# A change to a kernel

A Trainium2 kernel in Tile for eight cores. Each change is traced through the code before it is run; then its result is given, and at the end why.

## The inputs

From the reference program:

~~~python
kernel_name = 'mk_metaformer_d1_conv_nchw384_r2_8828d5'
~~~

The reference program's inputs, by name, type and shape, before any split over the cores:

~~~text
x: bfloat16 [1, 192, 128, 128]
L0_conv_spatial_interaction: bfloat16 [1, 1, 128, 128]
L0_conv_ln_w: bfloat16 [192]
L0_conv_ln_b: bfloat16 [192]
L0_conv_w_qkv: bfloat16 [576, 192]
L0_conv_w_dw: bfloat16 [576, 1, 3, 3]
L0_conv_w_proj: bfloat16 [192, 192]
L0_conv_temperature: bfloat16 [8, 1, 1]
L0_ffn_gate_w: bfloat16 [192, 4]
L0_ffn_gate_b: bfloat16 [4]
L0_ffn_w1: bfloat16 [4, 192, 768]
L0_ffn_b1: bfloat16 [4, 768]
L0_ffn_w2: bfloat16 [4, 768, 192]
L0_ffn_b2: bfloat16 [4, 192]
~~~

## The kernel

This version passes the check below.

~~~python
import ml_dtypes
import numpy as np
import concourse.bass as bass
import concourse.tile as tile
from concourse import mybir
F32 = mybir.dt.float32
BF = mybir.dt.bfloat16
ALU = mybir.AluOpType
ACT = mybir.ActivationFunctionType
AX = mybir.AxisListType
GROUPS = [list(range(8))]
C = 192
W = 128
ROWS = 16
NT = 16
PW = 130
COMBOS = [(0, 0), (1, 0), (1, 1), (2, 1)]
def input_shard_spec():
    return {"L0_conv_spatial_interaction": (None, None, ("core_a", "core_b", "hbm"), None)}
def _const_table():
    p = np.arange(128)
    cols = {}
    lo = np.zeros((128, 193), np.float32)
    hi = np.zeros((128, 193), np.float32)
    lo[p, p] = 1.0
    lo[:, 192] = 1.0
    hi[0:64, 192] = 1.0
    hi[np.arange(64), 128 + np.arange(64)] = 1.0
    ig = np.stack([lo, hi], 1)
    cols["m64"] = (p[:, None] % 64 == np.arange(64)[None, :]).astype(np.float32)
    hm = (p[:, None] // 24) == np.arange(4)[None, :]
    cols["hm"] = hm.astype(np.float32)
    dm = np.zeros((128, 96), np.float32)
    dm[np.arange(96), np.arange(96)] = 1.0
    cols["dm"] = dm
    cols["b2m"] = ((p[:, None] // 4) == np.arange(4)[None, :]).astype(np.float32)
    cols["tri"] = np.broadcast_to((np.arange(4)[None, :] < np.arange(4)[:, None]).astype(np.float32).reshape(1, 16), (128, 16))
    for n_, (g, h) in enumerate(COMBOS):
        ch = 64 * g + p % 64
        col = np.arange(96)
        cols[f"sq{n_}"] = (ch[:, None] == 96 * h + col[None, :]).astype(np.float32)
        cols[f"sk{n_}"] = ((ch[:, None] // 96 == h) & ((ch[:, None] % 96) // 24 == col[None, :] // 24)).astype(np.float32)
    for g in range(3):
        cols[f"m24{g}"] = ((64 * g + p % 64)[:, None] % 24 == np.arange(24)[None, :]).astype(np.float32)
    off, o, parts = {}, 0, []
    for k, v in cols.items():
        off[k] = (o, o + v.shape[1])
        o += v.shape[1]
        parts.append(v)
    return np.concatenate(parts, 1).astype(ml_dtypes.bfloat16), off, ig.astype(ml_dtypes.bfloat16)
def kernel(tc: tile.TileContext, ins: dict, outs: list) -> None:
    nc = tc.nc
    out = outs[0]
    x = ins["x"]
    s_in = ins["L0_conv_spatial_interaction"]
    lnw, lnb = ins["L0_conv_ln_w"], ins["L0_conv_ln_b"]
    wqkv, wdw, wproj = ins["L0_conv_w_qkv"], ins["L0_conv_w_dw"], ins["L0_conv_w_proj"]
    temp = ins["L0_conv_temperature"]
    gw, gb = ins["L0_ffn_gate_w"], ins["L0_ffn_gate_b"]
    w1, b1, w2, b2 = ins["L0_ffn_w1"], ins["L0_ffn_b1"], ins["L0_ffn_w2"], ins["L0_ffn_b2"]
    table_np, off, ig_np = _const_table()
    table = nc.inline_tensor(table_np, name="const_table")
    igt = nc.inline_tensor(ig_np, name="ident_table")
    hmask_np = np.ones((8, 2), np.float32)
    hmask_np[0, 0] = 0.0
    hmask_np[7, 1] = 0.0
    hmask_t = nc.inline_tensor(hmask_np, name="halo_mask")
    pid = nc.sync.partition_id()
    V, S, G, T, SY = nc.vector, nc.scalar, nc.gpsimd, nc.tensor, nc.sync
    PEng = mybir.EngineType.PE
    with (
        tc.sbuf_pool(name="const", bufs=1) as cp_,
        tc.sbuf_pool(name="work", bufs=1) as wk,
        tc.manual_schedule(engines={PEng}),
    ):
        pa_cm = tc.sbuf_pool(name="phA", bufs=1)
        pha = pa_cm.__enter__()
        x2 = x[0]
        xa = wk.tile([128, 18, W], BF, name="xa")
        xb = wk.tile([128, 18, W], BF, name="xb")
        wq = pha.tile([128, 5, C], BF, name="wq")
        cst = cp_.tile([128, table_np.shape[1]], BF, name="cst")
        ig = cp_.tile([128, 2, 197], BF, name="ig")
        iga, igb = ig[:, 0, :], ig[:, 1, :]
        lnc = pha.tile([128, 4], BF, name="lnc")
        wd = cp_.tile([128, 5, 9], BF, name="wd")
        s4 = cp_.tile([128, 2, 512], BF, name="s4")
        top = (pid * 16 + 127) % 128
        bot = (pid * 16 + 16) % 128
        V.memset(xb[64:128].rearrange("p r w -> p (r w)").bitcast(F32), 0.0)
        ones = cp_.tile([128, 512], BF, name="ones")
        V.memset(ones[:], 1.0)
        V.memset(ig[64:128, 1, 193:197], 0.0)
        V.memset(lnc[64:128, 1:4:2], 0.0)
        S.dma_start(out=wq[:, 0:4, :], in_=wqkv[0:512, :].rearrange("(t p) c -> p t c", p=128))
        S.dma_start(out=lnc[:, 0:1], in_=lnw[0:128].rearrange("(p f) -> p f", f=1))
        S.dma_start(out=lnc[0:64, 1:2], in_=lnw[128:192].rearrange("(p f) -> p f", f=1))
        G.dma_start(out=lnc[:, 2:3], in_=lnb[0:128].rearrange("(p f) -> p f", f=1))
        G.dma_start(out=lnc[0:64, 3:4], in_=lnb[128:192].rearrange("(p f) -> p f", f=1))
        G.dma_start(out=cst[:], in_=table[:])
        SY.dma_start(out=ig[:, :, 0:193], in_=igt[:])
        SY.dma_start(out=xa[:, 4:8, :], in_=x2[0:128, bass.ds(pid * 16 + 3, 4), :])
        SY.dma_start(out=xb[0:64, 4:8, :], in_=x2[128:192, bass.ds(pid * 16 + 3, 4), :])
        SY.dma_start(out=xa[:, 1:4, :], in_=x2[0:128, bass.ds(pid * 16, 3), :])
        SY.dma_start(out=xb[0:64, 1:4, :], in_=x2[128:192, bass.ds(pid * 16, 3), :])
        SY.dma_start(out=xa[:, 0:1, :], in_=x2[0:128, bass.ds(top, 1), :])
        SY.dma_start(out=xb[0:64, 0:1, :], in_=x2[128:192, bass.ds(top, 1), :])
        for d in range(2):
            G.dma_start(out=wq[64 * d:64 * d + 64, 4, :], in_=wqkv[512:576, :])
        SY.dma_start(out=xa[:, 8:17, :], in_=x2[0:128, bass.ds(pid * 16 + 7, 9), :])
        SY.dma_start(out=xb[0:64, 8:17, :], in_=x2[128:192, bass.ds(pid * 16 + 7, 9), :])
        SY.dma_start(out=xa[:, 17:18, :], in_=x2[0:128, bass.ds(bot, 1), :])
        SY.dma_start(out=xb[0:64, 17:18, :], in_=x2[128:192, bass.ds(bot, 1), :])
        hmask = cp_.tile([128, 2], F32, name="hmask")
        SY.dma_start(out=hmask[:], in_=hmask_t[bass.ds(pid, 1), :].to_broadcast([128, 2]))
        G.dma_start(out=ig[:, 0, 193:197], in_=gw[0:128, :])
        G.dma_start(out=ig[0:64, 1, 193:197], in_=gw[128:192, :])
        wdf = wdw.rearrange("o a b c -> o (a b c)")
        G.dma_start(out=wd[:, 0:4, :], in_=wdf[0:512, :].rearrange("(t p) k -> p t k", p=128))
        for d in range(2):
            G.dma_start(out=wd[64 * d:64 * d + 64, 4, :], in_=wdf[512:576, :])
        sv = s_in.rearrange("a b (q c r) w -> (a b) q c (r w)", q=2, c=2)
        for c in range(2):
            SY.dma_start(out=s4[64 * c:64 * c + 64, :, :], in_=sv[:, :, c, :].to_broadcast([64, 2, 512]))
        ident = ig[:, 0, 0:128]
        m64 = cst[:, off["m64"][0]:off["m64"][1]]
        hm = cst[0:96, off["hm"][0]:off["hm"][1]]
        dm = cst[0:96, off["dm"][0]:off["dm"][1]]
        tri = cst[:, off["tri"][0]:off["tri"][1]].rearrange("p (i j) -> p i j", j=4)
        col = lambda k: cst[:, off[k][0]:off[k][1]]
        m24 = cst[:, off["m240"][0]:off["m242"][1]].rearrange("p (g j) -> p g j", g=3)
        b2m = cst[:, off["b2m"][0]:off["b2m"][1]]
        wpa = cp_.tile([128, 192], BF, name="wpa")
        wpb = cp_.tile([64, 192], BF, name="wpb")
        SY.dma_start(out=wpa[:], in_=wproj[0:128, :])
        SY.dma_start(out=wpb[:], in_=wproj[128:192, :])
        tmp_b = cp_.tile([96, 2], BF, name="tmp_b")
        tv = temp.rearrange("(f h) a b -> h f (a b)", f=2)
        for h in range(4):
            SY.dma_start(out=tmp_b[24 * h:24 * h + 24, :], in_=tv[h:h + 1, :, 0].to_broadcast([24, 2]))
        gbb = cp_.tile([128, 4], BF, name="gbb")
        SY.dma_start(out=gbb[:], in_=gb[:].partition_broadcast(128))
        w1a = cp_.tile([128, 4, 768], BF, name="w1a")
        w1b = cp_.tile([128, 4, 768], BF, name="w1b")
        w2s = cp_.tile([128, 24, C], BF, name="w2s")
        b1s = cp_.tile([128, 24], BF, name="b1s")
        b2r = cp_.tile([16, C], BF, name="b2r")
        b2bc = cp_.tile([128, 4, C], BF, name="b2bc")
        SY.dma_start(out=w1a[:], in_=w1[:, 0:128, :].rearrange("e c h -> c e h"))
        for d in range(2):
            SY.dma_start(out=w1b[64 * d:64 * d + 64], in_=w1[:, 128:192, :].rearrange("e c h -> c e h"))
        SY.dma_start(out=w2s[:], in_=w2.rearrange("e (m p) d -> p (e m) d", p=128))
        SY.dma_start(out=b1s[:], in_=b1.rearrange("e (m p) -> p (e m)", p=128))
        for i in range(4):
            SY.dma_start(out=b2r[4 * i:4 * i + 4, :], in_=b2[:, :])
        SY.dma_start(out=b2bc[:].rearrange("p e d -> p (e d)"), in_=b2.rearrange("e d -> (e d)").partition_broadcast(128))
        e_c = cp_.tile([128, 4, 4], F32, name="e_c")
        V.memset(e_c[:], float(np.e))
        mhalf = cp_.tile([128, 4], F32, name="mhalf")
        V.memset(mhalf[:], -0.5)
        mone = cp_.tile([128, 4], F32, name="mone")
        V.memset(mone[:], -1.0)
        dum = cp_.tile([128, 1], F32, name="dum")
        S.activation(dum[:], mone[:, 0:1], ACT.Sqrt, scale=-1.0)
        wraw = pha.tile([128, 2, 640], BF, name="wraw")
        lncf = pha.tile([128, 4], F32, name="lncf")
        lm = pha.tile([128, 2, 128], BF, name="lm")
        wbias = cp_.tile([128, 5], F32, name="wbias")
        wqa = cp_.tile([128, 640], BF, name="wqa")
        wqb = cp_.tile([128, 640], BF, name="wqb")
        V.memset(wraw[64:128, 1].bitcast(F32), 0.0)
        V.memset(wqb[64:128].bitcast(F32), 0.0)
        V.tensor_copy(lncf[:, 0:2], lnc[:, 0:2])
        for i in range(2):
            V.tensor_scalar(out=lm[:, i, :], in0=ones[:, 0:128], scalar1=lncf[:, i:i + 1], scalar2=-1.0 / C, op0=ALU.mult, op1=ALU.mult)
        dg = cp_.tile([128, 5, 9, 64], BF, name="dg")
        def mk_diag(t):
            G.tensor_tensor(
                out=dg[:, t], in0=wd[:, t, :].unsqueeze(2).to_broadcast([128, 9, 64]),
                in1=m64.unsqueeze(1).to_broadcast([128, 9, 64]), op=ALU.mult)
        z = [(pha if g < 6 else wk).tile([128, 2, 512], BF, name=f"z{g}") for g in range(9)]
        zt = pha.tile([128, NT, 384], BF, name="zt")
        qk = [(wk if t == 3 else pha).tile([128, 18, PW], BF, name=f"qk{t}") for t in range(5)]
        for t in range(5):
            G.memset(qk[t][:, :, 0:1], 0.0)
            G.memset(qk[t][:, :, PW - 1:PW], 0.0)
        xsa = pha.tile([128, 18, W], BF, name="xsa")
        xsb = pha.tile([128, 18, W], BF, name="xsb")
        pay = pha.tile([96, 2, 49], F32, name="pay")
        n2 = pha.tile([128, 8], F32, name="n2")
        nhl = pha.tile([128, 6, 2], BF, name="nhl")
        k24 = pha.tile([128, 3, 2, 24], BF, name="k24")
        recv = pha.tile([96, 8, 98], F32, name="recv")
        wpt = cp_.tile([96, 2, 197], BF, name="wpt")
        gsum = cp_.tile([128, 4], F32, name="gsum")
        acc = wk.tile([128, NT, 197], F32, name="acc")
        abd = cp_.tile([96, 2, C], BF, name="abd")
        mt = cp_.tile([128, 3, 197], BF, name="mt")
        CH = [(0, 4), (4, 4), (8, 4), (12, 4), (16, 2)]
        a_ = 1.0 + 1e-5
        ps_cm = tc.psum_pool(name="ps", bufs=1)
        ps = ps_cm.__enter__()
        def big(shape, dt=F32):
            return ps.tile(shape, dt, tag="u", bufs=6, name="pbig")
        def sml(shape, dt=F32):
            return ps.tile(shape, dt, tag="y", bufs=2, name="psml")
        with tc.sbuf_pool(name="tmpA", bufs=3) as tp:
            rstds = {}
            def stats(ci):
                r0, nr = CH[ci]
                st = tp.tile([128, 2, 6], F32, name="st", bufs=2)
                var = tp.tile([128, 4, 2], F32, name="var", bufs=2)
                ss = tp.tile([128, 2], F32, name="ss", bufs=2)
                junk = tp.tile([128, C], BF, name="junk", bufs=2)
                for b in range(nr // 2):
                    px = big([128, 2, 193])
                    for i in range(2):
                        r = r0 + 2 * b + i
                        T.matmul(px[:, i, :], lhsT=xa[:, r, :], rhs=iga[:, 0:193], start=True, stop=False)
                        T.matmul(px[:, i, :], lhsT=xb[:, r, :], rhs=igb[:, 0:193], start=False, stop=True)
                    if b == 0:
                        for i in range(2):
                            V.bn_stats(out=st[:, i], in_=px[:, i, 0:192])
                            V.bn_aggr(out=var[:, i, :], in_=st[:, i])
                    else:
                        for i in range(2):
                            S.activation(junk[:], px[:, i, 0:192], ACT.Square, accum_out=ss[:, i:i + 1])
                        V.tensor_scalar(out=var[:, 2:4, 0], in0=px[:, :, 192], scalar1=1.0 / C, scalar2=None, op0=ALU.mult)
                        V.tensor_tensor(out=var[:, 2:4, 1], in0=var[:, 2:4, 0], in1=var[:, 2:4, 0], op=ALU.mult)
                        V.scalar_tensor_tensor(out=var[:, 2:4, 1], in0=ss[:], scalar=1.0 / C, in1=var[:, 2:4, 1], op0=ALU.mult, op1=ALU.subtract)
                rv = tp.tile([128, 4], F32, name="rv", bufs=5)
                rb = tp.tile([128, 4], BF, name="rb", bufs=5)
                V.tensor_scalar(out=rv[:, 0:nr], in0=var[:, 0:nr, 1], scalar1=a_, scalar2=1e-11, op0=ALU.mult, op1=ALU.add)
                S.activation(rv[:, 0:nr], rv[:, 0:nr], ACT.Sqrt)
                with nc.allow_low_precision(reason="bf16 operand of the broadcast matmul"):
                    V.reciprocal(rb[:, 0:nr], rv[:, 0:nr])
                rstds[ci] = rb
            def spread(ci):
                r0, nr = CH[ci]
                n = nr * W
                rb = rstds[ci]
                pr = big([128, 512])
                for i in range(nr):
                    T.matmul(pr[:, 128 * i:128 * i + 128], lhsT=rb[:, i:i + 1].to_broadcast([128, 128]), rhs=ident, start=True, stop=True)
                rs = tp.tile([128, 512], BF, name="rs", bufs=2)
                S.copy(rs[:, 0:n], pr[:, 0:n])
                for xs, xx, en in ((xsa, xa, V), (xsb, xb, G)):
                    en.tensor_tensor(out=xs[:, r0:r0 + nr, :].rearrange("p r w -> p (r w)"),
                                    in0=xx[:, r0:r0 + nr, :].rearrange("p r w -> p (r w)"), in1=rs[:, 0:n], op=ALU.mult)
            def qkv_chunk(t, ci):
                r0, nr = CH[ci]
                n = nr * W
                pq = big([128, 512], F32)
                T.matmul(pq[:, 0:n], lhsT=wqa[:, 128 * t:128 * t + 128], rhs=xsa[:, r0:r0 + nr, :], start=True, stop=False)
                T.matmul(pq[:, 0:n], lhsT=wqb[:, 128 * t:128 * t + 128], rhs=xsb[:, r0:r0 + nr, :], start=False, stop=True)
                if t == 1 or (t == 4 and ci in (1, 3)):
                    V.tensor_scalar(out=qk[t][:, r0:r0 + nr, 1:129], in0=pq[:, 0:n].rearrange("p (r w) -> p r w", w=W),
                                    scalar1=wbias[:, t:t + 1], scalar2=None, op0=ALU.add)
                else:
                    S.activation(qk[t][:, r0:r0 + nr, 1:129], pq[:, 0:n].rearrange("p (r w) -> p r w", w=W),
                                 ACT.Identity, bias=wbias[:, t:t + 1])
                if r0 == 0:
                    (G if t == 4 else V).tensor_scalar(out=qk[t][:, 0, 1:129], in0=qk[t][:, 0, 1:129], scalar1=hmask[:, 0:1], scalar2=None, op0=ALU.mult)
                if r0 == 16:
                    (G if t == 4 else V).tensor_scalar(out=qk[t][:, 17, 1:129], in0=qk[t][:, 17, 1:129], scalar1=hmask[:, 1:2], scalar2=None, op0=ALU.mult)
            def conv(t, which=(0, 1), evac=True):
                steps = [[(0, 0), (1, 0)], [(0, 1), (1, 1)]] if t < 4 else [[(0, 0), (1, 1)]]
                for step in [steps[i] for i in which if i < len(steps)]:
                    pc = {}
                    for r, q in step:
                        pc[r] = big([128, 512], F32)
                    for k in range(9):
                        dy, dx = k // 3, k % 3
                        for r, q in step:
                            for c in range(2):
                                ch = 2 * q + c
                                T.matmul(pc[r][64 * c:64 * c + 64, :], lhsT=dg[64 * r:64 * r + 64, t, k, :],
                                         rhs=qk[t][64 * r:64 * r + 64, 4 * ch + dy:4 * ch + dy + 4, dx:dx + W],
                                         start=(k == 0), stop=(k == 8))
                    if evac:
                        for r, q in step:
                            conv_out(t, r, q, pc[r])
                return pc
            def conv_out(t, r, q, pc, tp=None):
                g = 2 * t + r if t < 4 else 8
                if tp is None:
                    V.tensor_tensor(out=z[g][:, q, :], in0=pc[:], in1=s4[:, q, :], op=ALU.mult)
                else:
                    zc = tp.tile([128, 512], BF, name="zc", bufs=2)
                    S.copy(zc[:], pc[:])
                    G.tensor_tensor(out=z[g][:, q, :], in0=zc[:], in1=s4[:, q, :], op=ALU.mult)
            def w_transpose():
                for half in range(2):
                    K = (128, 64)[half]
                    pw = sml([128, 640], BF)
                    for t in range(5):
                        T.transpose(pw[0:K, 128 * t:128 * t + 128], wq[:, t, 128 * half:128 * half + K], ident)
                    S.copy(wraw[0:K, half, :], pw[0:K])
            def w_centre(o0, o1):
                pm_ = big([128, 512], F32)
                for i in range(2):
                    T.matmul(pm_[:, 0:o1 - o0], lhsT=lm[:, i, :], rhs=wraw[:, i, o0:o1], start=(i == 0), stop=(i == 1))
                for i, dst in enumerate((wqa, wqb)):
                    K = (128, 64)[i]
                    V.scalar_tensor_tensor(out=dst[0:K, o0:o1], in0=wraw[0:K, i, o0:o1], scalar=lncf[0:K, i:i + 1],
                                           in1=pm_[0:K, 0:o1 - o0], op0=ALU.mult, op1=ALU.add)
            def w_bias():
                pb_ = big([128, 512], F32)
                for t in range(5):
                    for i in range(2):
                        T.matmul(pb_[:, t:t + 1], lhsT=wraw[:, i, 128 * t:128 * t + 128], rhs=lnc[:, 2 + i:3 + i],
                                 start=(i == 0), stop=(i == 1))
                V.tensor_copy(wbias[:], pb_[:, 0:5])
            def norm(g):
                sqj = tp.tile([128, 1024], BF, name="sqj", bufs=2)
                S.activation(sqj[:], z[g][:].rearrange("p a b -> p (a b)"), ACT.Square, accum_out=n2[:, g:g + 1])
            def norm_half(g, q, dst):
                sqj = tp.tile([128, 1024], BF, name="sqj", bufs=2)
                S.activation(sqj[:, 0:512], z[g][:, q, :], ACT.Square, accum_out=n2[:, dst:dst + 1])
            warm = big([128, 512], F32)
            for _ in range(8):
                T.matmul(warm[:], lhsT=ones[:, 0:128], rhs=ones[:], start=True, stop=True)
            pm_cm = tc.manual_schedule(engines={PEng, mybir.EngineType.Pool})
            pm_cm.__enter__()
            mk_diag(0)
            mk_diag(1)
            w_transpose()
            stats(1)
            stats(0)
            w_centre(0, 256)
            w_bias()
            stats(2)
            spread(1)
            stats(3)
            spread(0)
            qkv_chunk(0, 1)
            stats(4)
            qkv_chunk(1, 1)
            spread(2)
            qkv_chunk(0, 0)
            qkv_chunk(1, 0)
            spread(3)
            qkv_chunk(0, 2)
            qkv_chunk(1, 2)
            spread(4)
            mk_diag(2)
            mk_diag(3)
            mk_diag(4)
            for ci in range(3, 5):
                qkv_chunk(0, ci)
                qkv_chunk(1, ci)
            pm_cm.__exit__(None, None, None)
            w_centre(256, 640)
            conv(0)
            norm(0)
            norm(1)
            for ci in range(5):
                qkv_chunk(2, ci)
            conv(1)
            ztv = zt[:].rearrange("p (q c j) k -> p q c j k", q=2, c=2)
            for q in range(2):
                for jp in range(2):
                    pt = sml([128, 2, 2, 256], BF)
                    for jj in range(2):
                        for g in range(4):
                            j = 2 * jp + jj
                            T.transpose(pt[:, :, jj, 64 * g:64 * g + 64], z[g][:, q, 128 * j:128 * j + 128], ident)
                    (S.copy if jp else V.tensor_copy)(ztv[:, q, :, 2 * jp:2 * jp + 2, 0:256], pt[:])
                    qkv_chunk(3, 2 * q + jp)
            qkv_chunk(3, 4)
            pre = {}
            def tok_x(k, bs=(0, 1), big=big):
                for b in bs:
                    pre[k, b] = big([128, 2, 197])
                    for i in range(2):
                        r = 4 * k + 2 * b + i + 1
                        T.matmul(pre[k, b][:, i, :], lhsT=xa[:, r, :], rhs=iga, start=(i == 0), stop=False)
                        T.matmul(pre[k, b][:, i, :], lhsT=xb[:, r, :], rhs=igb, start=False, stop=False)
            norm(2)
            norm(3)
            cm_cm = tc.manual_schedule(engines={PEng, mybir.EngineType.DVE, mybir.EngineType.Activation})
            cm_cm.__enter__()
            conv(2, (0,))
            norm_half(4, 0, 4)
            norm_half(5, 0, 5)
            conv(2, (1,))
            for q in range(2):
                pt = sml([128, 2, 4, 128], BF)
                for j in range(4):
                    for g in range(2):
                        T.transpose(pt[:, :, j, 64 * g:64 * g + 64], z[4 + g][:, q, 128 * j:128 * j + 128], ident)
                (V.tensor_copy if q else S.copy)(ztv[:, q, :, :, 256:384], pt[:])
                if q == 0:
                    for h in range(2):
                        pp = big([96, 197])
                        for i, (wp, ig) in enumerate(((wpa, iga), (wpb, igb))):
                            T.matmul(pp[:], lhsT=wp[:, 96 * h:96 * h + 96], rhs=ig[0:(128, 64)[i], :], start=(i == 0), stop=(i == 1))
                        S.copy(wpt[:, h, :], pp[:])
                    pg = big([128, 4])
                    T.matmul(pg[:], lhsT=ones[:, 0:128], rhs=iga[:, 193:197], start=True, stop=False)
                    T.matmul(pg[:], lhsT=ones[:, 0:128], rhs=igb[:, 193:197], start=False, stop=True)
                    V.tensor_copy(gsum[:], pg[:])
                    tok_x(0)
            norm_half(4, 1, 6)
            norm_half(5, 1, 7)
            V.tensor_tensor(out=n2[:, 4:6], in0=n2[:, 4:6], in1=n2[:, 6:8], op=ALU.add)
            V.tensor_copy(nhl[:, :, 0], n2[:, 0:6])
            V.tensor_tensor(out=nhl[:, :, 1], in0=n2[:, 0:6], in1=nhl[:, :, 0], op=ALU.subtract)
            V.tensor_tensor(out=k24[:], in0=m24.unsqueeze(2).to_broadcast([128, 3, 2, 24]),
                            in1=nhl[:, 3:6, :].unsqueeze(3).to_broadcast([128, 3, 2, 24]), op=ALU.mult)
            gr = big([96, 2, 96])
            order = list(range(NT))
            for i, n_ in enumerate(order):
                for h in range(2):
                    T.matmul(gr[:, h, :], lhsT=zt[:, n_, 96 * h:96 * h + 96], rhs=zt[:, n_, 192 + 96 * h:288 + 96 * h],
                             start=(i == 0 and h == 0), stop=(i == NT - 1 and h == 1))
            pn = sml([96, 2, 2, 25])
            for n_, (g, h) in enumerate(COMBOS):
                T.matmul(pn[:, h, :, 0:24], lhsT=col(f"sk{n_}"), rhs=k24[:, g], start=(n_ % 2 == 0), stop=(n_ % 2 == 1))
            for n_, (g, h) in enumerate(COMBOS):
                T.matmul(pn[:, h, :, 24], lhsT=col(f"sq{n_}"), rhs=nhl[:, g, :], start=(n_ % 2 == 0), stop=(n_ % 2 == 1))
            gm = tp.tile([96, 2, 4, 24], F32, name="gm", bufs=1)
            hmb = hm.unsqueeze(2).to_broadcast([96, 4, 24])
            V.tensor_tensor(out=gm[:], in0=gr[:].rearrange("p h (a b) -> p h a b", b=24), in1=hm.unsqueeze(1).unsqueeze(3).to_broadcast([96, 2, 4, 24]), op=ALU.mult)
            V.tensor_reduce(out=pay[:, :, 0:24], in_=gm[:].rearrange("p h a b -> p h b a"), axis=AX.X, op=ALU.add)
            pnl = tp.tile([96, 2, 25], F32, name="pnl", bufs=1)
            S.copy(pnl[:], pn[:, :, 1, :])
            V.tensor_tensor(out=pay[:, :, 24:49], in0=pn[:, :, 0, :], in1=pnl[:], op=ALU.add)
            with tc.collective(replica_groups=GROUPS, shared_outs=[recv[:]], sems=1) as cc:
                (rsem,) = cc.sems
                inc = cc.remote_dma_broadcast_einops(recv[:], pay[:].rearrange("p a b -> p (a b)"), remote_sem=rsem, repeat="R p f -> S p R f")
                cc.wait_inc(rsem, inc, acquire=[recv[:]])
            G.memset(abd[:], 0.0)
            b2blk = cp_.tile([16, 4, C], BF, name="b2blk")
            G.tensor_tensor(
                out=b2blk[:], in0=b2r[:].unsqueeze(1).to_broadcast([16, 4, C]),
                in1=b2m[0:16, :].unsqueeze(2).to_broadcast([16, 4, C]), op=ALU.mult)
            for ci in range(5):
                qkv_chunk(4, ci)
            pc3 = conv(3, (0,), False)
            red = tp.tile([96, 2, 49], F32, name="red", bufs=1)
            rview = recv[:].rearrange("p r (h f) -> p h f r", h=2)
            V.tensor_reduce(out=red[:, :, 24:49], in_=rview[:, :, 24:49, :], axis=AX.X, op=ALU.add)
            rk = tp.tile([96, 2, 25], F32, name="rk", bufs=1)
            V.tensor_scalar(out=rk[:], in0=red[:, :, 24:49], scalar1=1e-24, scalar2=None, op0=ALU.max)
            rks = tp.tile([96, 2, 25], F32, name="rks", bufs=1)
            S.activation(rks[:], rk[:], ACT.Sqrt)
            S.activation(dum[0:96], rks[:, 0, 0:1], ACT.Exp, scale=0.0)
            V.tensor_reduce(out=red[:, :, 0:24], in_=rview[:, :, 0:24, :], axis=AX.X, op=ALU.add)
            V.reciprocal(rk[:], rks[:])
            rq = tp.tile([96, 2], F32, name="rq", bufs=1)
            V.tensor_tensor(out=rq[:], in0=rk[:, :, 24], in1=tmp_b[:], op=ALU.mult)
            lg = tp.tile([96, 2, 24], F32, name="lg", bufs=1)
            for h in range(2):
                V.scalar_tensor_tensor(out=lg[:, h], in0=red[:, h, 0:24], scalar=rq[:, h:h + 1], in1=rk[:, h, 0:24], op0=ALU.mult, op1=ALU.mult)
            mx = tp.tile([96, 2], F32, name="mx", bufs=1)
            V.tensor_reduce(out=mx[:], in_=lg[:], axis=AX.X, op=ALU.max)
            V.tensor_tensor(out=lg[:], in0=lg[:], in1=mx[:].unsqueeze(2).to_broadcast([96, 2, 24]), op=ALU.subtract)
            for r in range(2):
                conv_out(3, r, 0, pc3[r], tp)
            ex = tp.tile([96, 2, 24], F32, name="ex", bufs=1)
            S.activation(ex[:], lg[:], ACT.Exp)
            S.activation(dum[0:96], ex[:, 0, 0:1], ACT.Sqrt)
            sm = tp.tile([96, 2], F32, name="sm", bufs=1)
            V.tensor_reduce(out=sm[:], in_=ex[:], axis=AX.X, op=ALU.add)
            V.reciprocal(sm[:], sm[:])
            for h in range(2):
                V.scalar_tensor_tensor(out=abd[:, h, 96 * h:96 * h + 96].rearrange("p (a b) -> p a b", b=24),
                                       in0=ex[:, h].unsqueeze(1).to_broadcast([96, 4, 24]), scalar=sm[:, h:h + 1],
                                       in1=hmb, op0=ALU.mult, op1=ALU.mult)
            pc4 = conv(4, (0,), False)
            conv_out(4, 0, 0, pc4[0])
            for g in range(3):
                pm = (big if g == 0 else sml)([128, 197])
                hs = {0: (0,), 1: (0, 1), 2: (1,)}[g]
                for h in hs:
                    for d in range(2):
                        T.matmul(pm[64 * d:64 * d + 64, :], lhsT=abd[:, h, 64 * g:64 * g + 64], rhs=wpt[:, h, :],
                                 start=(h == hs[0]), stop=(h == hs[-1]))
                V.tensor_copy(mt[:, g, :], pm[:])
            conv_out(4, 1, 1, pc4[1], tp)
        mv = wk.tile([128, NT, 2], F32, name="mv")
        gt = wk.tile([128, NT, 4], F32, name="gt")
        xta = wk.tile([128, NT, 128], BF, name="xta")
        xtb = wk.tile([128, NT, 128], BF, name="xtb")
        pa_cm.__exit__(None, None, None)
        with (
            tc.sbuf_pool(name="tmpB", bufs=3, reuse_waits="tile") as tp,
            tc.sbuf_pool(name="hp", bufs=3, reuse_waits="tile") as hp,
            tc.sbuf_pool(name="rcv", bufs=1) as rcv,
        ):
            rec = rcv.tile([96, 16 * 8 * 256], BF, name="rec")
            xns, gbfs = {}, {}
            def tok_cv(ks, bs=(0, 1)):
                for b in bs:
                    for i in range(2):
                        for g in range(3):
                            for k in ks:
                                q, c = k // 2, k % 2
                                j = 128 * (2 * b + i)
                                T.matmul(pre[k, b][:, i, :], lhsT=z[6 + g][64 * c:64 * c + 64, q, j:j + 128],
                                         rhs=mt[64 * c:64 * c + 64, g, :], start=False, stop=(g == 2 and i == 1))
            def tok_early(k):
                sl = slice(4 * k, 4 * k + 4)
                s2 = slice(4 * k + 2, 4 * k + 4)
                st = tp.tile([128, 2, 6], F32, name="ste")
                ss = tp.tile([128, 2], F32, name="ss")
                m2 = tp.tile([128, 2], F32, name="m2")
                junk = tp.tile([128, C], BF, name="junk")
                S.activation(mv[:, s2, 0], pre[k, 1][:, :, 192], ACT.Copy, scale=1.0 / C)
                for i in range(2):
                    S.activation(junk[:], pre[k, 1][:, i, 0:192], ACT.Square, accum_out=ss[:, i:i + 1])
                for i in range(2):
                    V.bn_stats(out=st[:, i], in_=pre[k, 0][:, i, 0:192])
                for i in range(2):
                    V.bn_aggr(out=mv[:, 4 * k + i], in_=st[:, i])
                V.tensor_tensor(out=m2[:], in0=mv[:, s2, 0], in1=mv[:, s2, 0], op=ALU.mult)
                V.scalar_tensor_tensor(out=mv[:, s2, 1], in0=ss[:], scalar=1.0 / C, in1=m2[:], op0=ALU.mult, op1=ALU.subtract)
                rstd = tp.tile([128, 4], F32, name="rstd")
                V.tensor_scalar(out=rstd[:], in0=mv[:, sl, 1], scalar1=1e-5, scalar2=None, op0=ALU.add)
                S.activation(rstd[:], rstd[:], ACT.Sqrt)
                V.reciprocal(rstd[:], rstd[:])
                nmr = tp.tile([128, 4], F32, name="nmr")
                V.scalar_tensor_tensor(out=nmr[:], in0=mv[:, sl, 0], scalar=-1.0, in1=rstd[:], op0=ALU.mult, op1=ALU.mult)
                xn = tp.tile([128, 4, C], BF, name="xn")
                for i in range(4):
                    src = pre[k, i // 2][:, i % 2, 0:192]
                    if i // 2 == 1:
                        S.activation(xn[:, i, :], src, ACT.Identity, scale=rstd[:, i:i + 1], bias=nmr[:, i:i + 1])
                    else:
                        V.tensor_scalar(out=xn[:, i, :], in0=src, scalar1=mv[:, 4 * k + i, 0:1],
                                        scalar2=rstd[:, i:i + 1], op0=ALU.subtract, op1=ALU.mult)
                xns[k] = (xn, rstd, nmr)
            def tok_acc(k):
                for b in range(2):
                    n_ = 4 * k + 2 * b
                    (V.tensor_copy if k else S.copy)(acc[:, n_:n_ + 2, :], pre[k, b][:])
            def tok_late_mm(k, b, pool):
                tok_x(k, (b,), pool)
                tok_cv((k,), (b,))
            def tok_late_acc(k, b):
                n_ = 4 * k + 2 * b
                V.tensor_copy(acc[:, n_:n_ + 2, :], pre[k, b][:])
            def tok_late(k, b):
                if b == 0:
                    xns[k] = [tp.tile([128, 4, C], BF, name="xn"), tp.tile([128, 4], F32, name="rstd"), tp.tile([128, 4], F32, name="nmr")]
                xn, rstd, nmr = xns[k]
                n_ = 4 * k + 2 * b
                st = tp.tile([128, 2, 6], F32, name="stl")
                for i in range(2):
                    V.bn_stats(out=st[:, i], in_=acc[:, n_ + i, 0:192])
                for i in range(2):
                    V.bn_aggr(out=mv[:, n_ + i], in_=st[:, i])
                lo = slice(2 * b, 2 * b + 2)
                V.tensor_scalar(out=rstd[:, lo], in0=mv[:, n_:n_ + 2, 1], scalar1=1e-5, scalar2=None, op0=ALU.add)
                G.tensor_tensor(out=rstd[:, lo], in0=rstd[:, lo], in1=mhalf[:, 0:2], op=ALU.pow)
            def tok_late2(k, b):
                xn, rstd, nmr = xns[k]
                n_ = 4 * k + 2 * b
                for i in range(2):
                    V.tensor_scalar(out=xn[:, 2 * b + i, :], in0=acc[:, n_ + i, 0:192], scalar1=mv[:, n_ + i, 0:1],
                                    scalar2=rstd[:, 2 * b + i:2 * b + i + 1], op0=ALU.subtract, op1=ALU.mult)
                if b == 1:
                    V.scalar_tensor_tensor(out=nmr[:], in0=mv[:, 4 * k:4 * k + 4, 0], scalar=-1.0, in1=rstd[:], op0=ALU.mult, op1=ALU.mult)
            def tok_tr(k):
                xn, rstd, nmr = xns[k]
                sl = slice(4 * k, 4 * k + 4)
                pt = sml([128, 2, 4, 128], BF)
                for i in range(4):
                    T.transpose(pt[:, 0, i, :], xn[:, i, 0:128], ident)
                for i in range(4):
                    for d in range(2):
                        T.transpose(pt[64 * d:64 * d + 64, 1, i, :], xn[:, i, 128:192], ident)
                V.tensor_copy(xta[:, sl, :], pt[:, 0])
                V.tensor_copy(xtb[:, sl, :], pt[:, 1])
            def gate(k):
                xn, rstd, nmr = xns[k]
                sl = slice(4 * k, 4 * k + 4)
                sraw = acc[:, sl, 193:197]
                sc = tp.tile([128, 4, 4], F32, name="sc")
                V.tensor_tensor(out=sc[:], in0=sraw, in1=rstd[:].unsqueeze(2).to_broadcast([128, 4, 4]), op=ALU.mult)
                s2_ = tp.tile([128, 4, 4], F32, name="s2_")
                V.tensor_tensor(out=s2_[:], in0=nmr[:].unsqueeze(2).to_broadcast([128, 4, 4]),
                                in1=gsum[:].unsqueeze(1).to_broadcast([128, 4, 4]), op=ALU.mult)
                V.tensor_tensor(out=s2_[:], in0=s2_[:], in1=gbb[:].unsqueeze(1).to_broadcast([128, 4, 4]), op=ALU.add)
                V.tensor_tensor(out=sc[:], in0=sc[:], in1=s2_[:], op=ALU.add)
                mx_ = tp.tile([128, 4], F32, name="mx_")
                V.tensor_reduce(out=mx_[:], in_=sc[:], axis=AX.X, op=ALU.max)
                V.tensor_tensor(out=sc[:], in0=sc[:], in1=mx_[:].unsqueeze(2).to_broadcast([128, 4, 4]), op=ALU.subtract)
                si = sc[:].unsqueeze(3).to_broadcast([128, 4, 4, 4])
                sj = sc[:].unsqueeze(2).to_broadcast([128, 4, 4, 4])
                ca = tp.tile([128, 4, 4, 4], BF, name="ca")
                cb = tp.tile([128, 4, 4, 4], BF, name="cb")
                V.tensor_tensor(out=ca[:], in0=sj, in1=si, op=ALU.is_gt)
                V.tensor_tensor(out=cb[:], in0=sj, in1=si, op=ALU.is_ge)
                V.tensor_tensor(out=cb[:], in0=cb[:], in1=tri.unsqueeze(1).to_broadcast([128, 4, 4, 4]), op=ALU.mult)
                V.tensor_tensor(out=ca[:], in0=ca[:], in1=cb[:], op=ALU.max)
                rank = tp.tile([128, 4, 4], F32, name="rank")
                V.tensor_reduce(out=rank[:], in_=ca[:], axis=AX.X, op=ALU.add)
                V.tensor_scalar(out=rank[:], in0=rank[:], scalar1=1.5, scalar2=None, op0=ALU.is_lt)
                e_ = tp.tile([128, 4, 4], F32, name="e_")
                G.tensor_tensor(out=e_[:], in0=e_c[:], in1=sc[:], op=ALU.pow)
                em = tp.tile([128, 4, 4], F32, name="em")
                G.tensor_tensor(out=em[:], in0=rank[:], in1=e_[:], op=ALU.mult)
                G.tensor_scalar(out=e_[:], in0=e_[:], scalar1=1e-9, scalar2=None, op0=ALU.mult)
                G.tensor_tensor(out=e_[:], in0=e_[:], in1=em[:], op=ALU.add)
                zs = tp.tile([128, 4, 2], F32, name="zs")
                G.tensor_tensor(out=zs[:], in0=e_[:, :, 0:2], in1=e_[:, :, 2:4], op=ALU.add)
                rz = tp.tile([128, 4], F32, name="rz")
                G.tensor_tensor(out=rz[:], in0=zs[:, :, 0], in1=zs[:, :, 1], op=ALU.add)
                G.tensor_tensor(out=rz[:], in0=rz[:], in1=mone[:], op=ALU.pow)
                G.tensor_tensor(out=gt[:, sl, :], in0=em[:], in1=rz[:].unsqueeze(2).to_broadcast([128, 4, 4]), op=ALU.mult)
                if k == 0:
                    gbf = tp.tile([128, 16], BF, name="gbf", bufs=1)
                    G.tensor_copy(gbf[:], gt[:, sl, :].rearrange("p a b -> p (a b)"))
                    gbfs[k] = gbf
            gtss = {}
            def bias2_t(k):
                pgt = sml([16, 128], BF)
                T.transpose(pgt[:], gbfs[k][:], ident)
                gts = tp.tile([16, 128], BF, name="gts")
                V.tensor_copy(gts[:], pgt[:])
                gtss[k] = gts
            def bias2(k, b):
                if True:
                    n_ = 4 * k + 2 * b
                    pb2 = sml([128, 2, C])
                    T.matmul(pb2[:], lhsT=gtss[k][:], rhs=b2blk[:, 2 * b:2 * b + 2, :], start=True, stop=True)
                    V.tensor_tensor(out=acc[:, n_:n_ + 2, 0:192], in0=acc[:, n_:n_ + 2, 0:192], in1=pb2[:], op=ALU.add)
            bts = {}
            def bias2_pool(k, e):
                ga = gt[:, 4 * k:4 * k + 4, e].unsqueeze(2).to_broadcast([128, 4, C])
                bb = b2bc[:, e, :].unsqueeze(1).to_broadcast([128, 4, C])
                if e == 0:
                    bts[k] = tp.tile([128, 4, C], F32, name="bt", bufs=1)
                    G.tensor_tensor(out=bts[k][:], in0=bb, in1=ga, op=ALU.mult)
                else:
                    be = tp.tile([128, 4, C], F32, name="be", bufs=1)
                    G.tensor_tensor(out=be[:], in0=bb, in1=ga, op=ALU.mult)
                    G.tensor_tensor(out=bts[k][:], in0=bts[k][:], in1=be[:], op=ALU.add)
            def bias2_add(k):
                a4 = acc[:, 4 * k:4 * k + 4, 0:192]
                V.tensor_tensor(out=a4, in0=a4, in1=bts[k][:], op=ALU.add)
            def up(n0, nt, e):
                h = hp.tile([128, 6, 512], BF, name="h", bufs=3)
                sl = slice(n0, n0 + nt)
                n = 128 * nt
                pus = []
                for m in range(6):
                    pu = big([128, 512])
                    T.matmul(pu[:, 0:n], lhsT=w1a[:, e, 128 * m:128 * m + 128], rhs=xta[:, sl, :], start=True, stop=False)
                    pus.append(pu)
                for m in range(6):
                    r = 64 * (m % 2)
                    T.matmul(pus[m][:, 0:n], lhsT=w1b[r:r + 64, e, 128 * m:128 * m + 128], rhs=xtb[r:r + 64, sl, :], start=False, stop=True)
                for m in range(6):
                    S.activation(h[:, m, 0:n], pus[m][:, 0:n], ACT.Gelu, bias=b1s[:, 6 * e + m:6 * e + m + 1])
                return h
            def down(n0, nt, e, h, ob, last=False):
                for b in range(nt // 2):
                    if last:
                        py2 = [big([128, 2, 96]) for _ in range(2)]
                        for m in range(6):
                            for hf in range(2):
                                for i in range(2):
                                    T.matmul(py2[hf][:, i, :], lhsT=h[:, m, 128 * i:128 * i + 128],
                                             rhs=w2s[:, 6 * e + m, 96 * hf:96 * hf + 96],
                                             start=(m == 0 and i == 0), stop=(m == 5 and i == 1))
                        for hf in range(2):
                            hc = slice(96 * hf, 96 * hf + 96)
                            for i in range(2):
                                V.scalar_tensor_tensor(out=ob[:, i, hc], in0=py2[hf][:, i, :], scalar=gt[:, n0 + i, e:e + 1],
                                                       in1=acc[:, n0 + i, hc], op0=ALU.mult, op1=ALU.add)
                        for hf in range(2):
                            finish_half(n0, ob, hf)
                        return
                    else:
                        py = sml([128, 2, C])
                        for i2 in range(2):
                            i = 2 * b + i2
                            for m in range(6):
                                T.matmul(py[:, i2, :], lhsT=h[:, m, 128 * i:128 * i + 128], rhs=w2s[:, 6 * e + m, :],
                                         start=(m == 0), stop=(m == 5))
                    for i2 in range(2):
                        i = 2 * b + i2
                        n_ = n0 + i
                        a1 = acc[:, n_, 0:192]
                        V.scalar_tensor_tensor(out=a1 if e < 3 else ob[:, i, :], in0=py[:, i2, :], scalar=gt[:, n_, e:e + 1],
                                               in1=a1, op0=ALU.mult, op1=ALU.add)
            def finish_half(n0, ob, hf):
                oa = tp.tile([96, 256], BF, name="oah", bufs=2)
                pa = sml([96, 256], BF)
                for i in range(2):
                    T.transpose(pa[:, 128 * i:128 * i + 128], ob[:, i, 96 * hf:96 * hf + 96], ident)
                V.tensor_copy(oa[:], pa[:])
                ra = rec[:, 2048 * n0 + 2048 * hf:2048 * n0 + 2048 * hf + 2048].rearrange("p (r f) -> p r f", r=8)
                rsem = next(osems)
                i1 = occ.remote_dma_broadcast_einops(ra, oa[:], remote_sem=rsem, repeat="R p f -> S p R f")
                occ.wait_inc(rsem, i1, acquire=[ra])
                ov = out[0].rearrange("c (r h) w -> c r (h w)", r=8)
                (S if hf else SY).dma_start(out=ov[96 * hf:96 * hf + 96, :, 128 * n0:128 * n0 + 256], in_=ra)
            def finish(n0, nt, ob):
                n = 256 * nt
                oa = tp.tile([96, 1024], BF, name="oa", bufs=2)
                oav = oa[:, 0:n].rearrange("p (h t) -> p h t", h=2)
                pa = sml([96, 2, nt * 128], BF)
                for i in range(nt):
                    for h in range(2):
                        T.transpose(pa[:, h, 128 * i:128 * i + 128], ob[:, i, 96 * h:96 * h + 96], ident)
                V.tensor_copy(oav, pa[:])
                ra = rec[:, 8 * n0 * 256:8 * (n0 + nt) * 256].rearrange("p (r f) -> p r f", r=8)
                rsem = next(osems)
                i1 = occ.remote_dma_broadcast_einops(ra, oa[:, 0:n], remote_sem=rsem, repeat="R p f -> S p R f")
                occ.wait_inc(rsem, i1, acquire=[ra])
                ov = out[0].rearrange("c (r h) w -> c r (h w)", r=8)
                for h in range(2):
                    SY.dma_start(out=ov[96 * h:96 * h + 96, :, 128 * n0:128 * (n0 + nt)], in_=ra[:, :, 128 * nt * h:128 * nt * (h + 1)])
            CK = [(0, 4), (4, 4), (8, 4), (12, 2), (14, 2)]
            STEPS = [(4 * k, 4, e) for k in range(3) for e in range(4)]
            STEPS += [(12, 4, 0), (12, 4, 1), (12, 2, 2), (12, 2, 3), (14, 2, 2), (14, 2, 3)]
            obs = [tp.tile([128, 4, C], BF, name="ob", bufs=2) for _ in range(2)]
            def keep_warm(n):
                warm = sml([128, 512])
                for _ in range(n):
                    T.matmul(warm[:], lhsT=ones[:, 0:128], rhs=ones[:], start=True, stop=True)
            tok_cv((0,))
            tok_early(0)
            pc3 = conv(3, (1,), False)
            tok_late_mm(1, 0, big)
            tok_acc(0)
            for r in range(2):
                conv_out(3, r, 1, pc3[r], tp)
            S.activation(dum[:], acc[:, 3, 0:1], ACT.Gelu)
            cm_cm.__exit__(None, None, None)
            ms_cm = tc.manual_schedule(engines={PEng, mybir.EngineType.DVE, mybir.EngineType.Pool})
            ms_cm.__enter__()
            tok_tr(0)
            occ_cm = tc.collective(replica_groups=GROUPS, shared_outs=[rec[:]], sems=6)
            occ = occ_cm.__enter__()
            osems = iter(occ.sems)
            tok_late_mm(1, 1, big)
            for b in range(2):
                tok_late_acc(1, b)
            gate(0)
            for b in range(2):
                tok_late(1, b)
            pend = None
            def late23(b, pool):
                for k in (2, 3):
                    tok_x(k, (b,), pool)
                tok_cv((2, 3), (b,))
                for k in (2, 3):
                    tok_late_acc(k, b)
                for k in (2, 3):
                    tok_late(k, b)
            def late2(k):
                for b in range(2):
                    tok_late2(k, b)
            head = {1: lambda: late23(0, sml)}
            mid = {2: lambda: bias2_t(0), 3: lambda: bias2(0, 0)}
            tail = {1: lambda: (late2(1), gate(1)), 2: lambda: (tok_tr(1), late23(1, big), bias2_pool(1, 0)),
                    3: lambda: (bias2(0, 1), late2(2), bias2_pool(1, 1)), 4: lambda: (gate(2), bias2_pool(1, 2)),
                    5: lambda: (late2(3), bias2_pool(1, 3)), 6: lambda: (tok_tr(2), bias2_add(1), gate(3)),
                    7: lambda: (bias2_pool(2, 0), bias2_pool(2, 1)), 8: lambda: bias2_pool(2, 2),
                    9: lambda: bias2_pool(2, 3), 10: lambda: (tok_tr(3), bias2_add(2), bias2_pool(3, 0)),
                    11: lambda: (bias2_pool(3, 1), bias2_pool(3, 2)), 12: lambda: bias2_pool(3, 3),
                    13: lambda: bias2_add(3)}
            for k in range(1, 4):
                mid[4 * k + 1] = lambda k=k: finish(*CK[k - 1], obs[(k - 1) % 2])
            mid[17] = lambda: finish(*CK[3], obs[1])
            none = lambda: None
            for st_, (n0, nt, e) in enumerate(STEPS):
                head.get(st_, none)()
                h = up(n0, nt, e)
                mid.get(st_, none)()
                if pend is not None:
                    down(*pend)
                pend = (n0, nt, e, h, obs[0 if n0 == 14 else (n0 // 4) % 2])
                tail.get(st_, none)()
            down(*pend, last=True)
            occ_cm.__exit__(None, None, None)
            ms_cm.__exit__(None, None, None)
        ps_cm.__exit__(None, None, None)
~~~

## The check

Each version is built for the chip and then run in the instruction-level simulator with its race detector on. The run must end, and the outputs must be finite and agree with the reference within bounds. A version can fail by a data race, a semaphore race, a deadlock, NaN or inf, wrong values, a read of memory that it has not written, or a refusal by the build. The simulator fills memory that was never written with NaN and refuses most reads of bytes that still belong to an earlier tile. Tile gives a tile its slot at its first write; tiles of one tag take their slots in the order in which the code first writes them, while other ready work may be reordered; a deadlock over slots is found when the kernel is built.

## Change 1, to the kernel above

~~~diff
--- before.py
+++ after.py
@@ -646,6 +646,18 @@
                 sl = slice(n0, n0 + nt)
                 n = 128 * nt
                 pus = []
+                if nt == 2:
+                    for m in range(6):
+                        if m % 2 == 0:
+                            pb_ = big([128, 2, 256])
+                        pus.append(pb_[:, m % 2, :])
+                        T.matmul(pus[m], lhsT=w1a[:, e, 128 * m:128 * m + 128], rhs=xta[:, sl, :], start=(m % 2 == 0), stop=False)
+                    for m in range(6):
+                        r = 64 * (m % 2)
+                        T.matmul(pus[m], lhsT=w1b[r:r + 64, e, 128 * m:128 * m + 128], rhs=xtb[r:r + 64, sl, :], start=False, stop=(m % 2 == 1))
+                    for m in range(6):
+                        S.activation(h[:, m, 0:n], pus[m], ACT.Gelu, bias=b1s[:, 6 * e + m:6 * e + m + 1])
+                    return h
                 for m in range(6):
                     pu = big([128, 512])
                     T.matmul(pu[:, 0:n], lhsT=w1a[:, e, 128 * m:128 * m + 128], rhs=xta[:, sl, :], start=True, stop=False)
@@ -716,8 +728,7 @@
                 for h in range(2):
                     SY.dma_start(out=ov[96 * h:96 * h + 96, :, 128 * n0:128 * (n0 + nt)], in_=ra[:, :, 128 * nt * h:128 * nt * (h + 1)])
             CK = [(0, 4), (4, 4), (8, 4), (12, 2), (14, 2)]
-            STEPS = [(4 * k, 4, e) for k in range(3) for e in range(4)]
-            STEPS += [(12, 4, 0), (12, 4, 1), (12, 2, 2), (12, 2, 3), (14, 2, 2), (14, 2, 3)]
+            STEPS = [(n0, nt, e) for n0, nt in CK for e in range(4)]
             obs = [tp.tile([128, 4, C], BF, name="ob", bufs=2) for _ in range(2)]
             def keep_warm(n):
                 warm = sml([128, 512])
@@ -764,7 +775,7 @@
                     7: lambda: (bias2_pool(2, 0), bias2_pool(2, 1)), 8: lambda: bias2_pool(2, 2),
                     9: lambda: bias2_pool(2, 3), 10: lambda: (tok_tr(3), bias2_add(2), bias2_pool(3, 0)),
                     11: lambda: (bias2_pool(3, 1), bias2_pool(3, 2)), 12: lambda: bias2_pool(3, 3),
-                    13: lambda: bias2_add(3)}
+                    14: lambda: bias2_add(3)}
             for k in range(1, 4):
                 mid[4 * k + 1] = lambda k=k: finish(*CK[k - 1], obs[(k - 1) % 2])
             mid[17] = lambda: finish(*CK[3], obs[1])
~~~

### Trace

1. Hunks in order.
 - Hunk 1: `up` gains a branch for `nt == 2`. It takes three `big([128, 2, 256])` tiles (tag `u`) and puts two values of m in each. Start flags go on even m, stop flags on odd m, and the Gelu reads the slices.
 - Hunk 2: `STEPS` is rebuilt from `CK`, so tokens 12-15 run as (12,2,e) for e=0..3 and then (14,2,e) for e=0..3.
 - Hunk 3: `bias2_add(3)` moves from tail 13 to tail 14.

2. Shapes and space in hunk 1. `[128, 2, 256]` in F32 is 512 × 4 = 2048 bytes per partition, which is one whole bank, the same as `big([128, 512])`. With nt=2, n = 256, so `pus[m] = pb_[:, m % 2, :]` is 256 columns wide. `xta[:, sl, :]` has 2 × 128 = 256 moving columns, so the widths match. `h[:, m, 0:n]` is also 256 wide. A call takes three slots of tag `u` instead of six, out of `bufs=6`. After the last `up`, `down(..., last=True)` takes two more `big` tiles. Slots are released by the Gelu reads, which wait on nothing later, so no slot cycle arises.

3. Do the start flags wipe a partner's partial sum? By hand for bank A (m=0, 1):
 - m=0 w1a, start=True: clears the bits of the bank and writes columns 0-255.
 - m=1 w1a, start=False: bits of columns 256-511 are clear, so it overwrites and sets them.
 - m=0 w1b, start=False: bits are set, so it adds.
 - m=1 w1b, start=False, stop=True: it adds.
 The only `first_mm` in the bank is the first matmul issued there, which the Trainium skill's PSUM page names as a working idiom for groups on disjoint columns. Values come out right if the writes land one after another. Banks B (m=2,3) and C (m=4,5) behave alike.

4. Do those writes land one after another? The second loop reads `r = 64 * (m % 2)` and `lhsT=w1b[r:r + 64, ...]`, `rhs=xtb[r:r + 64, sl, :]`.
 - m=0: operands on partitions 0-63, so row groups 0 and 1; output bank A, columns 0-255, partitions 0-127.
 - m=1: operands on partitions 64-127, so row groups 2 and 3; output bank A, columns 256-511, partitions 0-127.
 - m=2: row groups 0 and 1, bank B. m=3: row groups 2 and 3, bank B.
 - m=4 and m=5: the same pair on bank C.
 The two matmuls of each pair are neighbours on the PE queue, occupy disjoint row groups of the array, and write the same bank in all four quadrants. The TensorE page says that matmuls on distinct row groups run concurrently, starting about 4 ns apart. At N=256 a matmul streams for over 100 ns, so the two write streams overlap.

5. Does anything order the pair? The PSUM page says different row tiles may not access one bank at the same time, that the ISA does not prevent it, and that it raises PSUM_COLLISION at four or more fp32 columns; here there are 256. Disjoint columns do not help, since the conflict is by bank and quadrant. Both instructions are matmuls on PE, so the two get queue order only. In the added lines no other instruction stands between m=0 and m=1 of the w1b loop: the Gelu loop comes after all six, and the w1a matmuls come before. PE is in `manual_schedule`, so the written order is kept and the pair stays adjacent. Starting and finishing in program order does not keep the streams apart while both are draining.

6. Did the unchanged branch have the same pairing? With one `pu = big([128, 512])` per m, m=0 and m=1 went to different banks, so the alternating r met no shared bank. `conv` similarly gives each r its own `pc[r]`, and `tok_cv` with `ks` (2, 3) alternates c between separate `pre[k, b]` tiles. The sharing is new with hunk 1. The K=128 w1a matmuls cover all row groups, so their overlap with the w1b ones is not a row-tile pairing: m=0 w1b cannot run beside a full-array matmul as a different row tile.

7. Hunk 2 by index. There are 20 steps: 12..15 are (12,2,0..3) and 16..19 are (14,2,0..3).
 - Step 12: `pend` from step 11, (8,4,3), goes down into `obs[0]`. `mid[13]` then finishes `CK[2]` from `obs[0]`.
 - Step 16: `down` of step 15, (12,2,3), writes `obs[(12//4)%2]` = `obs[1]`.
 - Step 17: `mid[17]` finishes `CK[3]` from `obs[1]`, after that write.
 - End: `pend` is (14,2,3) with `obs[0]`, and `last=True` fits nt=2.
 Semaphores: `finish` runs at 5, 9, 13 and 17, and `finish_half` twice, six in all against `sems=6`. This closes.

8. Hunk 3. `bias2_pool(3, 3)` is issued in tail 12, and `bias2_add(3)` in tail 14 reads `bts[3]`. The first e=3 read of acc for tokens 12-13 is the `down` issued in step 16, and for 14-15 the last `down`. Both come after tail 14 on V, and the e<3 updates only add to acc, so order among them is immaterial. `xta` for tokens 12-15 comes from `tok_tr(3)` in tail 10, before step 12.

9. Weighing. Flags, shapes, slots, steps and semaphores all close. What remains is step 4: in every `nt == 2` call, first at step 12, three pairs of matmuls from different row tiles write one bank with nothing between them. This holds on every schedule, since the order on PE is fixed. The forecast is a PSUM bank conflict, reported as a data race; the residual doubt is only whether the detector models row-tile concurrency.

Verdict before the run: it fails with a data race (chance of passing: 17 in 100).

### Result

The version failed with a data race.

~~~text
concourse.bass_interp.WorkerRaceCondition: Worker process crashed during simulation: 4 (exit code 1), 5 (exit code 1), 6 (exit code 1), 7 (exit code 1), 8 (exit code 1)
Worker 4 raised bass_rust.PsumBankConflict: PSUM bank conflict (core 3): PE WRITE(pbig_2228) and the earlier PE WRITE(pbig_2228) both use PSUM bank 0, partitions 0-31, and nothing orders them: the earlier instruction is PE instruction #2248 and engine PE is only synchronized with PE instructions through #2180. PSUM collision: two Tensor Engine matmuls from different row tiles (stationary operands at SBUF partitions 0 and 64, tiling mode 64x128) write the same PSUM bank quadrant (partitions 0-127 and 0-127) without ordering. The PE array runs different row tiles of one tiling mode concurrently; [cut]
Prior Instruction I-2237 :  PE Matmult out=[dt.float32@pbig_2228_set:[[512, 128], [1, 256]]] in=[dt.bfloat16@xtb_1103_set+1536:[[2048, 64], [1, 256]], dt.bfloat16@w1b_160_set:[[3072, 64], [1, 128]]] start_tensor_calc=False stop_tensor_calc=False tile_size=(64, 128) tile_position=(0, 0) ldweights=False  layer=timed_kernel
Current Instruction I-2238 :  PE Matmult out=[dt.float32@pbig_2228_set+256:[[512, 128], [1, 256]]] in=[dt.bfloat16@xtb_1103_set+132608:[[2048, 64], [1, 256]], dt.bfloat16@w1b_160_set+196736:[[3072, 64], [1, 128]]] start_tensor_calc=False stop_tensor_calc=True tile_size=(64, 128) tile_position=(64, 0) ldweights=False  update:S[PE_88]+=8 layer=timed_kernel
Prior Instruction Traceback:
File "kernel.py", line 785, in kernel
h = up(n0, nt, e)
File "kernel.py", line 657, in up
T.matmul(pus[m], lhsT=w1b[r:r + 64, e, 128 * m:128 * m + 128], rhs=xtb[r:r + 64, sl, :], start=False, stop=(m % 2 == 1))
~~~

## Trying a fix

Steps 4 and 5 found it: I-2237 (m even, tile position (0, 0)) and I-2238 (m odd, (64, 0)) write `pbig_2228`, bank 0, at offsets 0 and 256. A repair needs one row tile per bank; both halves of `w1b` and `xtb` hold the same data, so choosing `r` by bank suffices.

~~~diff
--- before.py
+++ after.py
@@ -654,5 +654,5 @@
                         T.matmul(pus[m], lhsT=w1a[:, e, 128 * m:128 * m + 128], rhs=xta[:, sl, :], start=(m % 2 == 0), stop=False)
                     for m in range(6):
-                        r = 64 * (m % 2)
+                        r = 64 * (m // 2 % 2)
                         T.matmul(pus[m], lhsT=w1b[r:r + 64, e, 128 * m:128 * m + 128], rhs=xtb[r:r + 64, sl, :], start=False, stop=(m % 2 == 1))
                     for m in range(6):
~~~

The row starts become 0, 0, 64, 64, 0, 0 for m=0 to 5, so each bank sees one row tile and neighbouring row tiles write different banks. Flags, columns, three slots a call and values stay as they were. Reuse of a bank still waits for its Gelu reads. The new step order had not been reached by the check; `obs`, six semaphores and `bias2_add(3)` recount correctly, so a hidden second fault is unlikely. Chance of passing: 90 in 100.

The patched version passed the check.

The patched version passed; it was not run on a chip. The patch cures the fault: each bank now sees one row tile. It keeps the change and adds no wait, but gives up chances of overlap: neighbours on different row tiles fall from five to two per call. One clause of the forecast is false: "The new step order had not been reached"; the failing matmuls belong to step 12, (12, 2, 0), its first new step. "A repair needs one row tile per bank" is too strict: an ordering between the two row tiles' writes would also be a repair.

## Why change 1 failed

The deciding rule is in the Trainium skill's PSUM page and in the message: two row tiles of one tiling mode may not write one bank and quadrant at once, and software must order them. Before the change each m had its own bank through `pu = big([128, 512])`, so alternating `r` was harmless. A chip would be harmed: the page measured error 1004 at four or more fp32 columns per matmul.

The trace in hindsight. The forecast was right. Step 4 decided it by listing row groups and bank for each m, and step 5 rightly refused to accept PE queue order. The message settles step 9's doubt whether the detector models row tiles.

The recounts of the other hunks and of the space agree, and the patched version ran through them to the end: 2048 bytes per tile, 20 steps, six semaphores used by four `finish` and two `finish_half` calls, `bias2_add(3)` after `bias2_pool(3, 3)`. No run tested the second or third hunk alone.

To carry over. When matmul outputs are packed into a shared PSUM bank, check the start partition of each stationary operand with fewer than 128 rows: two matmuls of one tiling mode from different row tiles must not write the same quadrant of one bank without an ordering between them, even on disjoint columns with correct start flags. Separate banks avoid the conflict.
